# A change to a kernel

A Trainium2 kernel in raw Bass. Each change is traced through the code before it is run; then its result is given, and at the end why.

## The kernel

This version passes the check below. Parts that the changes do not touch are left out, as marked.

~~~python
import itertools
from contextlib import ExitStack
import concourse.bass as bass
from concourse import mybir
P = 128
T = 2048
N = 512
NCH = T // N
WD_AT = 38600
ARENA_W = WD_AT + 3 * 17 * P
NT = T // P
H, DK = 16, 8
# ... lines 13 to 19 left out
NS = 16
DI = 2
KC = 4
DTR = 8
E1, TOPK = 16, 8
NQ = NCH * NS
TURNS = NCH * (E1 + 1)
LAG = 4
LAST = NCH - 1
# ... lines 29 to 31 left out
def by_turn(*parts):
    table = {}
    for q, name, i in sorted(itertools.chain(*parts), key=lambda item: item[0]):
        table.setdefault(q, []).append((name, i))
    return table
SIDE_AT = {
    "pe": by_turn(chain("pe", [(5, "m_half"), (6, "m_out"), (7, "centre_x"), (8, "centreF"), (9, "varF"), (13, "g_router")]),
                  [(18, "Du0", 1), (19, "Du1", 1), (34, "Du0", 2), (50, "Du0", LAST), (51, "Du1", LAST)],
                  [(62, "g_router", 1), (45, "g_turn", 0), (NQ + 9, "g_turn", 1), (NQ + 15, "g_turn", 2), (NQ + 28, "g_turn", LAST)],
                  [(NQ + 8, "m_half", LAST), (NQ + 8, "m_out", LAST), (NQ + 11, "centreF", LAST), (NQ + 13, "varF", LAST), (NQ + 17, "g_router", LAST)]),
    "act": by_turn(chain("act", [(2, "y_copy"), (6, "gam"), (7, "sqF"), (9, "rsF"), (11, "modF"), (12, "g_act"), (12, "x_hi")]),
                   [(63, "g_act", 1), (46, "turned", 0), (NQ + 10, "turned", 1), (NQ + 16, "turned", 2), (NQ + 29, "turned", LAST)],
                   [(NQ + 11, "sqF", LAST), (NQ + 14, "rsF", LAST), (NQ + 16, "modF", LAST), (NQ + 18, "g_act", LAST), (NQ + 19, "x_hi", LAST)]),
    "dve": by_turn(chain("dve", [(10, "normF")]), [(NQ + 5, "gated", LAST), (NQ + 9, "x_mamba", LAST), (NQ + 15, "normF", LAST)],
                   [(start + k // pace, f"gating{k}", i) for i, (start, pace) in enumerate(((28, 1), (NQ + 1, 4), (NQ + 6, 1), (NQ + 20, 1))) for k in range(4)]),
    "pool": by_turn(chain("pool", [(1, "gated"), (7, "x_mamba"), (12, "x_lo")]), [(NQ + 20, "x_lo", LAST)]),
}
def side_names(name, i):
    if name.startswith("gating"):
        return G_LAST if name[-1] == "0" and i == LAST else G_STEPS[int(name[-1])]
    if name == "g_act" and i < LAST:
        return ["g_act", "g_one"]
    return SIDE_STEPS.get(name, [name])
# ... lines 55 to 62 stand in the diff
RAW_AT = {24 + 4 * k: k + 2 for k in range(WD_PARTS - 2)}
CARRY_TURNS = 2
GATE_PE = {1: [("gate0", 1)], 2: [("gate1", 1)], 3: [("gate0", 2)], 4: [("gate1a", 2)], 5: [("gate1", 2)],
           6: [("gate0a", 3)], 7: [("gate0", 3)], 8: [("gate1a", 3)], 9: [("gate1", 3)],
           10: [("z0", 2)], 11: [("z1", 2)], 12: [("z0", 3)], 13: [("z1", 3)], 14: [("z0", 1)], 15: [("z1", 1)]}
GATE_ACT = {1: ("gate", 0, 1), 2: ("gate", 1, 1), 3: ("gate", 0, 2), 5: ("gate", 1, 2), 7: ("gate", 0, 3), 9: ("gate", 1, 3),
            10: ("z", 0, 2), 11: ("z", 1, 2), 12: ("z", 0, 3), 13: ("z", 1, 3), 14: ("z", 0, 1), 15: ("z", 1, 1)}
STEP_POOL = {4: ("dtg_0", 1), 6: ("dtg_1", 1), 8: ("du_0", 1), 10: ("du_1", 1), 12: ("z0_full", 2), 14: ("z1_full", 2), 15: ("z0_full", 3), 16: ("z1_full", 3),
# ... lines 71 to 77 stand in the diff
       "dt_b0", "dt_b1", "D0", "D1", "cb0", "cb1"] + [f"cw{c}_{j}" for c in range(DI) for j in range(KC)] + \
    [f"A{c}_{n}" for c in range(DI) for n in range(NS)]
CORE = {"centre": P, "mean": P, "eye": P}
CST = {"head_sum": P, "gn_mean": P, "gn_centre": P, "reduce": 2 * 32, "spread": DK * P}
CSTB = {"iota": E0 * CAP, "tri": P, "ones": P, "rank": NT * E0, "seg": NT * E0, "iota_p": E0, "b_switch": NT * E0,
        "w_switch": E0, "b1": E0 * NF, "b2": E0 * P}
WC = {"diag": DI * P, "in": 2 * DI * P, "xp": DI * (DI * P + 3 * 2 * NS + 3 * DTR), "dtp": DI * P, "out": DI * P, "gate": E1, "g_bias": NT // NCH * E1}
BC3 = 3 * 2 * NS
XPW = DI * P + 3 * 2 * NS + 3 * DTR
DT3 = slice(BC3, BC3 + 3 * DTR)
WA = {"Wr": P, "Wk": P, "Wv": P, "Wg": P, "Wo": P, "wA": LORA, "wB": P, "w1": F, "w2": F}
def columns(widths):
    at, out = 0, {}
    for name, w in widths.items():
        out[name] = (at, w)
        at += w
    return out, at
# ... lines 95 to 115 left out
def sequences():
# ... lines 117 to 228 left out
    add(dve, [("kept_x", 0), ("kept_x", 1)], sums(0), places(3), one("xb_zero"), [("kept_x", 2)], sums(1), norm_e(0), [("kept_x", 3)], sums(2), norm_e(1), sums(3), conv(0, 0), norm_e(2), conv(1, 0), norm_e(3),
        conv(0, 1), conv(1, 1), one("dt_w"), conv(0, 2), rest(0), conv(1, 2), conv(0, 3), rest(1), conv(1, 3), one("a_neg", "st_zero"), rest(2), [("bc_hi", LAST), ("bc_r1", LAST), ("dt_hi", LAST), ("dt_parts", LAST)],
# ... lines 231 to 235 left out
    def y_names(q):
        j, y = divmod(q - LAG, NS)
        return ([("Du1", 2)] if (j, y) == (2, 0) else []) + [(f"y{y}_{c}", j) for c in range(DI)]
    for q in range(NQ + TURNS + LAG_E):
        i, n = divmod(q, NS)
        m = q - NQ
        mi, e = divmod(m, E1 + 1)
        if q < NQ:
            decs = [(f"dec{n}_0", i), (f"dec{n}_1", i)]
            act += decs
            if q in MID_AT:
                act.append(("bc_mid", MID_AT[q]))
            pe.append((f"b{n}", i))
            if q < LAG:
                pe += GATE_PE.get(q, [])
            if q == 0:
                pe += [("Du0", 0), ("Du1", 0)]
# ... lines 253 to 261 stand in the diff
            pe.append((f"hd{(m - LAG_E) % (E1 + 1)}", (m - LAG_E) // (E1 + 1)))
        if LAG <= q and q in GATE_PE:
            pe += GATE_PE[q]
        if q < NQ:
            side_add("pe", q)
        if q in GATE_ACT:
            kind, c, j = GATE_ACT[q]
            act += [(f"gate{c}_tanh", j), (f"gate{c}_two", j)] if kind == "gate" else [(f"z{c}_tanh", j), (f"z{c}_half", j), (f"z{c}_one", j)]
        side_add("act", q)
# ... lines 271 to 276 stand in the diff
            act.append((f"h_hi{(m - 1) % (E1 + 1)}", (m - 1) // (E1 + 1)))
        if q + 1 < NQ:
            dve.append((f"dbu{(q + 1) % NS}", (q + 1) // NS))
        if q < NQ:
            dve += [(f"st{n}_0", i), (f"st{n}_1", i)]
            pool += [(f"sc{n}_0", i), (f"sc{n}_1", i)]
            if q in STEP_POOL:
                pool.append(STEP_POOL[q])
            if q in LO_AT:
                pool.append(("bc_lo", LO_AT[q]))
            if n % CARRY_TURNS == CARRY_TURNS - 1:
                pool.append((f"carry{n // CARRY_TURNS}", i))
        side_add("dve", q)
        side_add("pool", q)
        if 0 <= m < TURNS:
            dve += [(f"hh{e}", mi)] + ([(f"hw{e}", mi)] if e < E1 else [])
            pool.append((f"h_lo{e}", mi))
            if mi and e == LAG_E + 1:
                dve.append(("x_out", mi - 1))
    dve.append(("x_out", NCH - 1))
# ... lines 297 to 305 left out
def build(nc, X_in, vec_in, core_in, cst_in, wA_in, wmod_in, cstB_in, wB1_in, wB2_in, wC_in, sel_in, wD_in, out):
# ... lines 307 to 321 left out
    with ctx:
        def sb(name, shape, dt=f32):
            return ctx.enter_context(nc.sbuf_tensor(name, shape, dt))
        def sem(name):
            return ctx.enter_context(nc.semaphore(name))
# ... lines 327 to 336 left out
        c_loaded = [sem(f"c_loaded{k}") for k in range(C_RING)]
        row_loaded = [sem(f"row_loaded{k}") for k in range(W_SLOTS)]
        wd_loaded = [sem(f"wd_loaded{k}") for k in range(WD_PARTS)]
        finished = {e: sem(f"{e}_done") for e in SEQ}
        order = {e: list(steps) for e, steps in SEQ.items()}
        def upto(step, i=0):
            engine, n = count[step, i]
            return finished[engine], n
        def done(step, i=0):
            engine, n = count[step, i]
            assert order[engine].pop(0) == (step, i), (step, i)
            return finished[engine], 1
        def turn(step, q):
            return upto(step.format(q % NS), q // NS)
        def column(step, q):
            return upto(step.format(ORDER[q % DK]), q // DK)
        def expert(step, q):
            return upto(step.format(q % (E1 + 1)), q // (E1 + 1))
        def weighted(q):
            return expert("hw{}" if q % (E1 + 1) < E1 else "hh{}", q)
        X = sb("x", [P, T])
        vec = sb("vec", [P, len(VEC)])
        core = sb("core", [P, core_n])
        mod = sb("mod", [P, 12])
        mtmp = sb("mtmp", [P, 24])
# ... lines 362 to 375 stand in the diff
            return vec[:, k:k + 1]
        def area(at, n):
            return ARENA[:, at:at + n]
        def CORE_(name):
            a, w = core_at[name]
            return core[:, a:a + w]
# ... lines 382 to 393 left out
        wd_flat = over_arena("wD", WD_AT, 3 * (E1 + 1) * P, f32r)
        SV = T + 1
        S = area(0, DK * SV).rearrange("p (v t) -> p v t", v=DK)
        H1 = area(0, T + 1)
        XX = area(1 * 2052, T)
        M0 = area(2 * 2052, T)
        M1 = area(3 * 2052, T)
        at = DK * SV
# ... lines 402 to 429 left out
        HT = over_arena("h_turned", WD_AT, 2 * T, f32r).rearrange("p (s t) -> p s t", s=2)
        OH1 = over_arena("onehot", WD_AT + 2 * T, T, f32r).rearrange("p (s c) -> p s c", s=2)
        YB = over_arena("y", WD_AT, 2 * E0 * P, f32r).rearrange("p (s e m) -> p s e m", s=2, e=E0)
        Y32 = area(33000, 2 * P).rearrange("p (s m) -> p s m", s=2)
        at = DK * SV + 7 * T
        BUF = area(at, E0 * CAP)
        HS = area(at + 1024, 2 * N).rearrange("p (s f t) -> p s f t", s=2, f=NF)
        small = lambda k: area(2780 + k * P, P)
        TOKEN_ROW = [small(k)[0:NT] for k in (7, 8)]
        small3 = lambda k: small(k).rearrange("p (t e) -> p t e", e=E0)
        tiny = lambda k: area(at + 3072 + k * NT, NT)
        ST = area(0, ST_RING * N).rearrange("p (k t) -> p k t", k=ST_RING)
        te_at, xbp_at, wide_at = 8200, 12296, 16400
        assert te_at + 2 * T <= xbp_at and xbp_at + DI * (T + 3) <= wide_at
        TE = area(te_at, T)
        HC = over_arena("layer_in", WD_AT + 2 * T, T, f32)
        tanh_at = [te_at + (2 + c) * N for c in range(DI)] + [WD_AT + E0 * 2 * P + k * N for k in range(4)]
        assert tanh_at[-1] + N <= WD_AT + 2 * T
        ZT = {(c, i): over_arena(f"z_tanh{c}_{i}", tanh_at[2 * (i - 1) + c], N, f32) for i in range(1, NCH) for c in range(DI)}
        XBP = area(xbp_at, DI * (T + 3)).rearrange("p (c t) -> p c t", c=DI)
        at = wide_at
        U, Z, DTG, DU = (area(at + j * DI * T, DI * T).rearrange("p (c t) -> p c t", c=DI) for j in range(4))
        at += 4 * DI * T
# ... lines 453 to 459 stand in the diff
        raw_at = prc_at + PR_RING * N
        assert raw_at + 2 * WD_STEP * P <= wide_at
        PRC = ring(area(prc_at, PR_RING * N), PR_RING)
        WRAW = ring(area(raw_at, 2 * WD_STEP * P), 2)
        R1 = area(place_at[0], T)
        DT_HI, DT_X, DT_WHI, DT_W = (over_arena(name, at_k, n, f32r)[DT3] for name, at_k, n in
                                     (("dt_hi", place_at[0], T), ("dt_x", wide_at + 4 * DI * T + C_RING * N, T), ("dt_w_hi", 2780, DI * P), ("dt_w", WD_AT + 3 * T, DI * P)))
        SPR0 = area(te_at, DI * N).rearrange("p (c t) -> p c t", c=DI)
        def step_size(c, i):
            return SPR0[:, c, :] if i == 0 else ch(DU[:, c, :], i)
        HD, TF = Z[:, 0, :], Z[:, 1, :]
# ... lines 471 to 480 stand in the diff
        DIAG = lambda c: WC_("diag")[:, c * P:(c + 1) * P]
        GAM = lambda i: ch(DTG[:, 0, :], i)
        WEIGHT = lambda i: TF[:, i * N + 128:i * N + 192]
# ... lines 484 to 493 stand in the diff
        def scores(i, k):
            return gate_bank(i, 64 * k, 64 * (k + 1))
        def ch(buf, i, off=0):
            return buf[:, i * N + off:(i + 1) * N + off]
        def half(h, i, rows=P):
            return ps[0:rows, (4 * h + i) * N:(4 * h + i + 1) * N]
        def bank(b, lo=0, hi=P):
            return ps[lo:hi, b * N:(b + 1) * N]
        modcol = lambda layer, k: mod[:, 6 * layer + k:6 * layer + k + 1]
        SA, CA, GA, SB_, CB, GB = range(6)
        block = ctx.enter_context(nc.Block())
        def bcast(col2, e):
            return col2.unsqueeze(2).to_broadcast([P, col2.shape[1], e])
# ... lines 507 to 510 left out
        def _(sp):
# ... lines 512 to 520 left out
            sp.dma_start(sel[:], sel_in).then_inc(wc_loaded, 16)
# ... lines 522 to 532 left out
            def keep_c_rows(i):
                sp.wait_ge(*upto("bc_r1", i))
                sp.dma_start(c_rows[i * NS:(i + 1) * NS, :], ch(R1, i)[NS:2 * NS]).then_inc(c_rows_kept, 16)
            def c_row(q):
# ... lines 537 to 539 left out
                if q >= C_RING:
                    sp.wait_ge(*turn("sc{}_1", q - C_RING))
                sp.dma_start(CBR[:, q % C_RING, :], c_rows[q:q + 1, :].partition_broadcast(P)).then_inc(c_loaded[q % C_RING], 16)
            def raw_weights(k):
                if k >= 2:
                    sp.wait_ge(*upto("w_lo", k - 2))
# ... lines 546 to 561 left out
            def weight_row(i, e):
                r = i * E1 + e
                if e == 0:
                    sp.wait_ge(*upto("g_turned", i))
                    sp.dma_start(rows[i * E1:(i + 1) * E1, :], WT[i]).then_inc(rows_kept, 16)
                    sp.wait_ge(rows_kept, 16 * (i + 1))
                if r == 0:
                    sp.wait_ge(*upto("w_lo", WD_PARTS - 1))
                elif r == 3:
                    sp.wait_ge(*upto(f"sc{NS - 1}_1", NCH - 1))
                if r >= W_SLOTS:
                    sp.wait_ge(*upto(f"hw{(r - W_SLOTS) % E1}", (r - W_SLOTS) // E1))
                sp.dma_start(ROW[r % W_SLOTS], rows[i * E1 + e:i * E1 + e + 1, :].partition_broadcast(P)).then_inc(row_loaded[r % W_SLOTS], 16)
# ... lines 575 to 582 left out
        def _(pe):
# ... lines 584 to 625 left out
            def gn_var(i):
                pe.wait_ge(*upto("gn_sq", i))
                pe.wait_ge(*(column("scan{}", (2 * DK - 1) if i == 0 else NR - 1) if i % 2 == 0 else upto("o", LAST - 1 + i // 2)))
# ... lines 629 to 696 left out
            for i in range(NCH + 1):
# ... lines 698 to 705 left out
                if i == 1:
                    pe.wait_ge(*upto("f_x_hi", LAST))
# ... lines 708 to 866 left out
            def y_sum(q):
# ... lines 868 to 870 left out
                for c in range(DI):
                    pe.wait_ge(*upto(f"sc{n}_{c}", i))
                    mm(bank(c + 2 * (i % 2)), CORE_("eye"), PRC[:, (2 * q + c) % PR_RING, :], start=False, stop=(n == NS - 1)).then_inc(*done(f"y{n}_{c}", i))
# ... lines 874 to 884 left out
            def centre_f(i):
# ... lines 886 to 889 left out
                else:
                    pe.wait_ge(*upto("g_turned", 1))
                    pe.wait_ge(*upto("x_mamba", i))
                    mm(b, CORE_("centre"), ch(X, i), start=True, stop=True).then_inc(*done("centreF", i))
            def var_f(i):
                pe.wait_ge(*upto("sqF", i))
                mm(bank(2 * (i % 2)), CORE_("mean"), ch(TF, i), start=True, stop=True).then_inc(*done("varF", i))
# ... lines 897 to 903 left out
            def g_turn(i):
# ... lines 905 to 907 left out
                elif i == 1:
                    pe.wait_ge(*upto("gated_1", LAST))
                elif i == 2:
# ... lines 911 to 920 left out
            def product(out, k, x, wait_lo, start=True, stop=True):
                for wp, xp, last in ((0, 0, False), (1, 0, False), (0, 1, True)):
                    if last and wait_lo:
                        pe.wait_ge(*upto(*wait_lo))
                    r = mm(out, w_parts[wp][:, k, :], x[xp], start=start and (wp, xp) == (0, 0), stop=stop and last)
                return r
            def down(m):
                i, e = divmod(m, E1 + 1)
# ... lines 929 to 948 stand in the diff
            for q in range(NQ):
                i, n = divmod(q, NS)
# ... lines 951 to 958 stand in the diff
                if q == 0:
# ... lines 960 to 974 stand in the diff
                if m < LAG - 1:
                    y_sum(NQ + m + 1 - LAG)
                if m >= LAG_E:
                    down(m - LAG_E)
        @block.scalar
        def _(act):
# ... lines 981 to 988 left out
            def rsqrt_of(k, h, buf, eps, waits, i):
                for w in waits:
                    act.wait_ge(*upto(w, i))
                A(ch(buf, i), half(h, i), ACT.Ln, bias=eps).then_inc(*done(f"ln{k}", i))
                act.wait_ge(*upto(f"ln{k}", i))
                A(ch(buf, i), ch(buf, i), ACT.Exp, scale=-0.5).then_inc(*done(f"rs{k}", i))
            def rsqrt(k, h, buf, eps, waits):
                for i in range(NCH):
                    rsqrt_of(k, h, buf, eps, waits, i)
# ... lines 998 to 1014 left out
            A(spread_r, C("spread"), ACT.Copy).then_inc(*done("spread_r"))
# ... lines 1016 to 1020 left out
            def gn_gates(i):
# ... lines 1022 to 1024 left out
                A(ch(V, i), ch(G, i), ACT.Copy, scale=col("gn_b")).then_inc(*done("gn_b_gate", i))
                act.wait_ge(*upto("gn_b_gate", i))
                A(ch(G, i), ch(G, i), ACT.Copy, scale=col("gn_w")).then_inc(*done("gn_w_gate", i))
            def v_hi(i):
                act.wait_ge(*upto("v_copy", i))
                A(ch(v_parts[:, 0, :], i), ch(V, i), ACT.Copy).then_inc(*done("v_hi", i))
            def r_copy(i):
                act.wait_ge(*upto("r", i))
                A(ch(R, i), half(0, i), ACT.Copy).then_inc(*done("r_copy", i))
# ... lines 1034 to 1046 left out
            for q in range(NR):
                i, v = q // DK, ORDER[q % DK]
                if q % DK == 0:
# ... lines 1050 to 1054 left out
                    A(bank(2 + i % 2), ch(DEC, i), ACT.Copy).then_inc(*done("decay_bank", i))
                if q == 0:
                    nc.scalar.preload_act_table_set("silu_and_others")
                if kv_aside(q):
# ... lines 1059 to 1061 left out
                    A(KVX[:, (q // KV_AHEAD) % 2, :], bank(4 + q % 4), ACT.Copy).then_inc(*done(f"spread_copy{v}", i))
                if 0 <= q - GATE_COLUMN < NCH:
                    act.wait_ge(*upto("g", q - GATE_COLUMN))
                    A(ch(G, q - GATE_COLUMN), bank(0), ACT.Silu).then_inc(*done("g_silu", q - GATE_COLUMN))
# ... lines 1066 to 1101 left out
            def f_hi(f, i):
# ... lines 1103 to 1105 left out
                A(f_parts[0][:, f, :], GEL[:, f, :], ACT.Copy).then_inc(*done(f"f_hi{f}", i))
# ... lines 1107 to 1121 left out
            def h_turned(q):
                act.wait_ge(*upto("h_turn", 4 * q + 3))
                A(ch(HT[:, 0, :], q), half(1, q), ACT.Copy).then_inc(*done("h_turned", q))
# ... lines 1125 to 1131 left out
            A(TOKEN_ROW[0], bank(1, 0, NT)[:, 2 * P:3 * P], ACT.Copy).then_inc(*done("slot_row"))
            act.wait_ge(*upto("scale_turn"))
            A(TOKEN_ROW[1], bank(2, 0, NT)[:, 2 * P:3 * P], ACT.Copy).then_inc(*done("scale_row"))
            act.wait_ge(*upto("dispatch", NT - 1))
            A(BUF[:, 0:N], bank(0), ACT.Copy).then_inc(*done("buf0"))
# ... lines 1137 to 1144 left out
            for e in range(E0):
                act.wait_ge(*upto("y_sum", e))
                A(YB[:, 0, e, :], Y32[:, e % 2, :], ACT.Copy).then_inc(*done("y_hi", e))
# ... lines 1148 to 1152 left out
            def xb_copy(i):
                for c in range(DI):
                    act.wait_ge(*upto(f"xb{c}", i))
                    A(XBP[:, c, i * N + 3:(i + 1) * N + 3], half(1 - c, i), ACT.Copy).then_inc(*done(f"xb{c}_copy", i))
                    A(half(1 - c, i), half(1 - c, i), ACT.Identity, scale=col(f"cw{c}_{KC - 1}"), bias=col(f"cb{c}")).then_inc(*done(f"xb{c}_scaled", i))
# ... lines 1158 to 1161 left out
            A(ABASE[:], vec[:, a0:a0 + DI * NS], ACT.Exp).then_inc(*done("a_exp"))
# ... lines 1163 to 1173 left out
            def proj_out(i):
                act.wait_ge(*upto("bc", i))
                A(ch(BC, i), half(1, i, BC3), ACT.Copy, scale=col("b_rows")[0:BC3]).then_inc(*done("bc_hi", i))
                A(ch(DT_HI, i), half(1, i)[DT3], ACT.Copy, scale=col("x_sign")[DT3]).then_inc(*done("dt_hi", i))
            def u(i):
                for c in range(DI):
                    act.wait_ge(*upto(f"conv{c}_{KC - 2}", i))
                    A(ch(U[:, c, :], i), half(1 - c, i), ACT.Silu).then_inc(*done(f"u{c}", i))
            def z_silu(c):
                act.wait_ge(*upto(f"z{c}", 0))
                A(ch(Z[:, c, :], 0), half(c, 0), ACT.Silu).then_inc(*done(f"z{c}_silu", 0))
            def bc_mid(i):
                act.wait_ge(*upto("bc_r1", i))
                A(ch(BC, i)[0:64], ch(R1, i)[0:64], ACT.Copy).then_inc(*done("bc_mid", i))
            def gate_tanh(c, i):
                act.wait_ge(*upto(f"gate{c}", i))
                A(ch(DTG[:, c, :], i), half(c, 0) if i == 0 else bank(2 + c), ACT.Tanh, scale=0.5).then_inc(*done(f"gate{c}_tanh", i))
                if i:
                    act.wait_ge(*upto(f"gate{c}_tanh", i))
                    A(ch(DTG[:, c, :], i), ch(DTG[:, c, :], i), ACT.Identity, bias=col("two")).then_inc(*done(f"gate{c}_two", i))
# ... lines 1194 to 1197 left out
            def z_parts(c, i):
                act.wait_ge(*upto(f"z{c}", i))
                A(ZT[c, i], bank(2 + c), ACT.Tanh, scale=0.5).then_inc(*done(f"z{c}_tanh", i))
                A(ch(Z[:, c, :], i), bank(2 + c), ACT.Copy, scale=0.5).then_inc(*done(f"z{c}_half", i))
# ... lines 1202 to 1205 left out
            A(DT_WHI, WC_("dtp")[DT3], ACT.Copy, scale=col("w_sign")[DT3]).then_inc(*done("dt_w_hi"))
# ... lines 1207 to 1223 left out
            def sq_f(i):
                act.wait_ge(*upto("centreF", i))
                A(ch(TF, i), bank(2 * (i % 2) + 1), ACT.Square).then_inc(*done("sqF", i))
            def rs_f(i):
# ... lines 1228 to 1230 left out
                A(ch(TF, i), bank(2 * (i % 2)), ACT.Ln, bias=col("eps5")).then_inc(*done("lnF", i))
                act.wait_ge(*upto("lnF", i))
                A(ch(TF, i), ch(TF, i), ACT.Exp, scale=-0.5).then_inc(*done("rsF", i))
                if i == NCH - 1:
                    nc.scalar.preload_act_table_set("silu_and_others")
            def y_copy(i):
                for c in range(DI):
                    act.wait_ge(*upto(f"y{NS - 1}_{c}", i))
                    A(ch(U[:, c, :], i), bank(c + 2 * (i % 2)), ACT.Copy).then_inc(*done(f"y_copy_{c}", i))
            def gam(i):
                act.wait_ge(*upto("m_out", i))
                A(GAM(i), bank(2 * (i % 2)), ACT.Copy, scale=modcol(1, GA)).then_inc(*done("gam", i))
            def mod_f(i):
                act.wait_ge(*upto("normF", i))
                A(ch(HD, i), ch(HD, i), ACT.Identity, scale=modcol(1, CB), bias=modcol(1, SB_)).then_inc(*done("modF", i))
# ... lines 1246 to 1253 left out
            def x_hi(i):
                act.wait_ge(*upto("modF", i))
                A(ch(x_parts[:, 0, :], i), ch(HD, i), ACT.Copy).then_inc(*done("x_hi", i))
            act.wait_ge(*upto("a_neg"))
            def decays(q):
                i, n = divmod(q, NS)
                if q == 0:
                    act.wait_ge(*upto("sp_1", LAST))
                for c in range(DI):
                    if q:
                        act.wait_ge(*turn(f"st{{}}_{c}", q - 1))
                    if n == 0:
                        act.wait_ge(*upto(f"dtg_{c}", i))
                    A(bank(6 + c), ch(DTG[:, c, :], i), ACT.Exp,
                      scale=ABASE[:, c * NS + n:c * NS + n + 1]).then_inc(*done(f"dec{n}_{c}", i))
                if q in MID_AT:
                    bc_mid(MID_AT[q])
            def split(k):
                act.wait_ge(wd_loaded[k], 16)
                if k == 0:
                    act.wait_ge(*upto("bc_lo", LAST))
                A(w_parts[0][:, wd_part(k), :], raw_part(k), ACT.Copy).then_inc(*done("w_hi", k))
            def turned(i):
                act.wait_ge(*upto("g_turn", i))
                if i:
                    act.wait_ge(*upto(f"y{NS - 1}_1", NCH - 1))
                A(WT[i], bank(TURN_BANK[i], 0, E1), ACT.Copy).then_inc(*done("g_turned", i))
            side = {"y_copy": y_copy, "gam": gam, "sqF": sq_f, "rsF": rs_f, "modF": mod_f, "g_act": g_act, "x_hi": x_hi, "turned": turned}
            def side_work(q):
                if q in GATE_ACT:
                    kind, c, i = GATE_ACT[q]
                    (gate_tanh if kind == "gate" else z_parts)(c, i)
                for name, j in SIDE_AT["act"].get(q, ()):
# ... lines 1287 to 1309 stand in the diff
        @block.vector
        def _(dve):
            tt, ts, stt = nc.vector.tensor_tensor, nc.vector.tensor_scalar, nc.vector.scalar_tensor_tensor
            red = nc.vector.tensor_reduce
            dve.wait_ge(*upto("c_exp"))
            ts(mtmp[:, 2:4], mtmp[:, 0:2], 1.0, None, ALU.add).then_inc(*done("c_one"))
# ... lines 1316 to 1318 left out
            tt(mtmp[:, 4:6], mtmp[:, 0:2], vec[:, VEC.index("c0"):VEC.index("c1") + 1], ALU.mult).then_inc(*done("c_silu"))
            def norm_of(k, h, dst, buf, layer, scale, shift, i):
                dve.wait_ge(*upto(f"rs{k}", i))
                tt(ch(dst, i), half(h, i), ch(buf, i), ALU.mult).then_inc(*done(f"norm{k}", i))
                dve.wait_ge(*upto(f"norm{k}", i))
                ts(ch(dst, i), ch(dst, i), modcol(layer, scale), modcol(layer, shift), ALU.mult, ALU.add).then_inc(*done(f"mod{k}", i))
            def norm(k, h, dst, buf, layer, scale, shift):
                for i in range(NCH):
                    norm_of(k, h, dst, buf, layer, scale, shift, i)
            def norm_a(i):
                dve.wait_ge(*upto("rsA", i))
                tt(ch(HLN, i), half(0, i), ch(T1, i), ALU.mult).then_inc(*done("normA", i))
# ... lines 1331 to 1357 left out
            tt(m3[:, :, 2], s3, a3, ALU.mult).then_inc(*done("mod_gate"))
# ... lines 1359 to 1363 left out
            def xx(i):
                dve.wait_ge(*upto("normB", i))
                tt(ch(XX, i), ch(H1, i), ch(H1, i, 1), ALU.subtract).then_inc(*done("xx", i))
# ... lines 1367 to 1386 left out
            def bonus(i):
                dve.wait_ge(*upto("head_ruk", i))
                tt(ch(BONUS, i), bank(1), ch(V, i), ALU.mult).then_inc(*done("bonus", i))
            dve.wait_ge(*upto("mix_g", LAST))
            nc.vector.memset(S[:, :, 0:1], 0.0).then_inc(*done("s_zero"))
            dve.wait_ge(*upto("s_zero"))
            def kv(q):
                i, v = q // DK, ORDER[q % DK]
                dve.wait_ge(*upto(f"spread{v}", i))
                tt(bank(4 + q % 4), bank(4 + q % 4), ch(K, i), ALU.mult).then_inc(*done(f"kv{v}", i))
            def o(i):
                dve.wait_ge(*upto(f"reduce{ORDER[-1]}", i))
                tt(ch(O, i), bank(i % 2), ch(BONUS, i), ALU.add).then_inc(*done("o", i))
# ... lines 1400 to 1424 left out
            def x1(i):
                dve.wait_ge(*upto("wo", i))
                tt(ch(HLN, i), half(1, i), ch(HLN, i), ALU.add).then_inc(*done("x1", i))
# ... lines 1428 to 1448 left out
            def f_lo(f, i):
# ... lines 1450 to 1452 left out
                tt(f_parts[1][:, f, :], GEL[:, f, :], f_parts[0][:, f, :].bitcast(f32), ALU.subtract).then_inc(*done(f"f_lo{f}", i))
            for i in range(NCH + 1):
                if i < NCH:
                    f_lo(1, i)
                if i:
                    b = half(0, i - 1)
                    dve.wait_ge(*upto("down3", i - 1))
                    tt(b, b, ch(HLN, i - 1), ALU.add).then_inc(*done("ffn_sum", i - 1))
# ... lines 1461 to 1479 left out
            step("r_logit", tt, flat(0), ps[:, 0:NT * E0], CB_("b_switch"), ALU.add, waits=[("router",)])
# ... lines 1481 to 1487 left out
            def h_turned_lo(i):
                dve.wait_ge(*upto("h_turned", i))
                tt(ch(HT[:, 1, :], i), half(1, i), ch(HT[:, 0, :], i).bitcast(f32), ALU.subtract).then_inc(*done("h_turned_lo", i))
# ... lines 1491 to 1534 left out
            for e in range(E0):
                for j in range(3):
                    if j == 2:
# ... lines 1538 to 1540 left out
                        tt(Y32[:, e % 2, :], bank(2 + e % 2)[:, 0:P], CB_("b2")[:, e * P:(e + 1) * P], ALU.add).then_inc(*done("y_sum", e))
# ... lines 1542 to 1545 left out
                tt(YB[:, 1, e, :], Y32[:, e % 2, :], YB[:, 0, e, :].bitcast(f32), ALU.subtract).then_inc(*done("y_lo", e))
# ... lines 1547 to 1549 left out
            def moe_sums(i):
                dve.wait_ge(*upto("kept_x", i))
                dve.wait_ge(*upto(f"combine{E0 - 1}", i))
                tt(ch(HB, i), half(0, i), ch(HB, i), ALU.add).then_inc(*done("moe_sum", i))
# ... lines 1554 to 1556 left out
            def norm_e(i):
                dve.wait_ge(*upto("rsE", i))
                tt(ch(HC, i), half(1, i), ch(TE, i), ALU.mult).then_inc(*done("normE", i))
            def bc_r1(i):
                dve.wait_ge(*upto("bc_hi", i))
                tt(ch(R1, i)[0:BC3], half(1, i, BC3), ch(BC, i), ALU.subtract).then_inc(*done("bc_r1", i))
# ... lines 1563 to 1568 left out
            def conv(c, i):
                dve.wait_ge(*upto(f"xb{c}_scaled", i))
                for j in range(KC - 1):
                    if j:
                        dve.wait_ge(*upto(f"conv{c}_{j - 1}", i))
                    stt(half(1 - c, i), XBP[:, c, i * N + j:(i + 1) * N + j], col(f"cw{c}_{j}"), half(1 - c, i),
                        ALU.mult, ALU.add).then_inc(*done(f"conv{c}_{j}", i))
# ... lines 1576 to 1607 left out
            dve.wait_ge(*upto("bc", LAST))
            ts(ch(BC, LAST), half(1, LAST, BC3), col("b_rows")[0:BC3], None, ALU.mult).then_inc(*done("bc_hi", LAST))
            bc_r1(LAST)
            ts(ch(DT_HI, LAST), half(1, LAST)[DT3], col("x_sign")[DT3], None, ALU.mult).then_inc(*done("dt_hi", LAST))
            dt_parts(LAST)
            for c in range(DI):
                dve.wait_ge(*upto(f"sp_{c}", 0))
                stt(ch(DTG[:, c, :], 0), ch(DTG[:, c, :], 0), 2.0, step_size(c, 0), ALU.add, ALU.mult).then_inc(*done(f"dtg_{c}", 0))
            def dbu(q):
                i, n = divmod(q, NS)
                dve.wait_ge(*upto(f"b{n}", i))
                if n == 0:
                    dve.wait_ge(*upto("du_1", i))
# ... lines 1621 to 1627 stand in the diff
                stt(ch(X, i), bank(2 * (i % 2)), modcol(1, GA), ch(X, i), ALU.mult, ALU.add).then_inc(*done("x_mamba", i))
            def norm_f(i):
                dve.wait_ge(*upto("rsF", i))
                tt(ch(HD, i), bank(2 * (i % 2) + 1), ch(TF, i), ALU.mult).then_inc(*done("normF", i))
            def gated(i):
                for c in range(DI):
                    dve.wait_ge(*upto(f"y{NS - 1}_{c}", i))
                    tt(ch(U[:, c, :], i), bank(c + 2 * (i % 2)), ch(Z[:, c, :], i), ALU.mult).then_inc(*done(f"gated_{c}", i))
            dbu(0)
            def states(q):
                i, n = divmod(q, NS)
                for c in range(DI):
                    k = 2 * n + c
                    dve.wait_ge(*upto(f"dec{n}_{c}", i))
                    dve.wait_ge(*upto(f"dbu{n}", i))
                    if q >= ST_RING // DI:
                        dve.wait_ge(*carried(q - ST_RING // DI))
                    nc.vector.tensor_tensor_scan(ST[:, k % ST_RING, :], bank(6 + c), DBU[:, (2 * q + c) % DBU_RING, :], CARRY[:, k:k + 1],
                                                 ALU.mult, ALU.add).then_inc(*done(f"st{n}_{c}", i))
            def carried(q):
                i, n = divmod(q, NS)
                return upto(f"carry{n // CARRY_TURNS}", i)
# ... lines 1650 to 1658 left out
            def gate_top(i):
                dve.wait_ge(*upto("g_score" if i < LAST else "g_half", i))
                tt(SELECT(i), scores(i, 0), WC_("g_bias"), ALU.add).then_inc(*done("g_sel", i))
# ... lines 1662 to 1678 left out
            side = {"normF": norm_f, "gated": gated, "x_mamba": x_mamba,
# ... lines 1680 to 1683 left out
            for q in range(NQ):
                if q + 1 < NQ:
                    dbu(q + 1)
                states(q)
                side_work(q)
            def x_out(i):
                dve.wait_ge(*upto(f"hd{E1}", i))
                dve.wait_ge(*upto("x_mamba", i))
                stt(ch(X, i), bank(hd_bank(i)), modcol(1, GB), ch(X, i), ALU.mult, ALU.add).then_inc(*done("x_out", i))
            for q in range(TURNS):
                i, e = divmod(q, E1 + 1)
                k = q % 2
                side_work(NQ + q)
                dve.wait_ge(*upto(f"silu{e}", i))
# ... lines 1698 to 1710 stand in the diff
        @block.gpsimd
        def _(pool):
            mul = lambda o, a, b: nc.gpsimd.tensor_tensor(o, a, b, ALU.mult)
            nc.gpsimd.memset(H1[:, 0:1], 0.0).then_inc(*done("h1_zero"))
            for i in range(NCH):
                pool.wait_ge(*upto("v_hi", i))
# ... lines 1717 to 1760 left out
            def bc_lo(i):
                pool.wait_ge(*upto("bc_mid", i))
                nc.gpsimd.tensor_tensor(ch(BC, i)[0:32], ch(R1, i)[0:32], ch(BC, i)[0:32], ALU.subtract).then_inc(*done("bc_lo", i))
            def dtg(c, i):
                pool.wait_ge(*upto(f"gate{c}_two", i))
                mul(ch(DTG[:, c, :], i), ch(DTG[:, c, :], i), step_size(c, i)).then_inc(*done(f"dtg_{c}", i))
            def du(c, i):
# ... lines 1768 to 1770 left out
                mul(ch(DU[:, c, :], i), ch(U[:, c, :], i), step_size(c, i)).then_inc(*done(f"du_{c}", i))
# ... lines 1772 to 1781 left out
            def x_mamba(i):
                pool.wait_ge(*upto("centreF", i))
                nc.gpsimd.tensor_tensor(ch(X, i), GAM(i), ch(X, i), ALU.add).then_inc(*done("x_mamba", i))
            def times_c(q):
                i, n = divmod(q, NS)
                for c in range(DI):
                    pool.wait_ge(*upto(f"st{n}_{c}", i))
                    pool.wait_ge(c_loaded[q % C_RING], 16 * (q // C_RING + 1))
                    if q >= LAG:
                        pool.wait_ge(*turn(f"y{{}}_{c}", q - LAG))
                    mul(PRC[:, (2 * q + c) % PR_RING, :], ST[:, (2 * q + c) % ST_RING, :], CBR[:, q % C_RING, :]).then_inc(*done(f"sc{n}_{c}", i))
            def x_lo(i):
                pool.wait_ge(*upto("x_hi", i))
                nc.gpsimd.tensor_tensor(ch(x_parts[:, 1, :], i), ch(HD, i), ch(x_parts[:, 0, :], i).bitcast(f32), ALU.subtract).then_inc(*done("x_lo", i))
            def split(k):
                pool.wait_ge(*upto("w_hi", k))
                nc.gpsimd.tensor_tensor(w_parts[1][:, wd_part(k), :], raw_part(k), w_parts[0][:, wd_part(k), :].bitcast(f32),
                                        ALU.subtract).then_inc(*done("w_lo", k))
            def carry(q):
                i, n = divmod(q, NS)
                k, w = 2 * (n + 1 - CARRY_TURNS), 2 * CARRY_TURNS
                nc.gpsimd.tensor_copy(CARRY[:, k:k + w], ST[:, k % ST_RING:k % ST_RING + w, N - 1]).then_inc(*done(f"carry{n // CARRY_TURNS}", i))
            side = {"gated": gated, "x_mamba": x_mamba, "x_lo": x_lo}
# ... lines 1805 to 1807 left out
            for q in range(NQ):
# ... lines 1809 to 1817 left out
                if q in LO_AT:
                    bc_lo(LO_AT[q])
                if q % CARRY_TURNS == CARRY_TURNS - 1:
                    carry(q)
                side_work(q)
            for q in range(TURNS):
# ... lines 1824 to 1832 stand in the diff
    import numpy as np
    import concourse.bacc as bacc
    from concourse.bass_utils import run_bass_kernel_spmd
    a = {k: np.asarray(v) for k, v in inputs.items()}
    def by_value(w, axis):
        s = w.shape
# ... lines 1839 to 1890 left out
    core = np.concatenate([c[n].astype(np.float32) for n in CORE], 1)
# ... lines 1892 to 1900 left out
    sel = np.zeros((3, 2 * NS, NS, P), np.float32)
    sel[:, np.arange(NS), np.arange(NS)] = 1
    sel = sel.reshape(96, NS, P).astype(bf)
# ... lines 1904 to 1907 left out
    for name, v in arrays.items():
        arrays[name] = v = np.ascontiguousarray(v)
        aps.append(nc.dram_tensor(f"in_{name}", v.shape, mybir.dt.from_np(v.dtype), kind="ExternalInput").ap())
# ... lines 1911 to 1914 left out
~~~

## The check

Each version is built for the chip and then run in the instruction-level simulator with its race detector on. The run must end, and the outputs must be finite and agree with the reference within bounds. A version can fail by a data race, a semaphore race, a deadlock, NaN or inf, wrong values, a read of memory that it has not written, or a refusal by the build. The simulator fills memory that was never written with NaN and refuses most reads of bytes that still belong to an earlier tile.

## Change 1, to the kernel above

~~~diff
--- before.py
+++ after.py
@@ -55,8 +55,9 @@
 TURN_BANK = (2, 3, 1, 1)
 GATE_BANK = (1, 0, 1, 3)
 TAKEN = -2.7182817e38
-LAG_E = 3
-W_SLOTS = 8
+LAG_E = 4
+H_PARTS = LAG_E + 1
+W_SLOTS = 7
 H_RING = 3
 WD_PARTS, WD_STEP = 9, 6
 SPLIT_AT = {18 + 4 * k: k for k in range(WD_PARTS)}
@@ -71,7 +72,14 @@
              17: ("dtg_0", 2), 20: ("dtg_1", 2), 21: ("du_0", 2), 24: ("du_1", 2), 25: ("z0_full", 1), 28: ("z1_full", 1),
              29: ("dtg_0", 3), 32: ("dtg_1", 3), 36: ("du_0", 3), 40: ("du_1", 3)}
 MID_AT, LO_AT = {0: 1, 1: 2, 2: 3}, {3: 1, 5: 2, 7: 3}
-C_RING, DBU_RING, PR_RING, ST_RING = 4, 6, 2 * LAG, 8
+C_RING, DBU_RING, PR_RING, ST_RING = 4, 4, 2 * LAG, 8
+EARLY_AT = {31: 0, 32: 1, 33: 2, 34: 3, 35: 4, 36: 5, 37: 6, 38: 7, 40: 8, 41: 9, 42: 10, 45: 11, 47: 12, 49: 13, 51: 14, 52: 15, 54: 16, 60: 17}
+EARLY = len(EARLY_AT)
+ONE_BANK = 30
+def b_bank(q):
+    return 4 + q % 2 if q < ONE_BANK else 4
+def b_before(q):
+    return next((p for p in range(q - 1, -1, -1) if b_bank(p) == b_bank(q)), None)
 ROUTE_SCALE = 2.826
 VEC = ["ln1_w", "mu_r", "mu_k", "mu_v", "mu_w", "mu_g", "w0", "u", "gn_w", "gn_b", "ln2_w",
        "c0", "c1", "b_rows", "eps5", "eps6", "two", "one", "x_low", "x_sign", "w_low", "w_sign",
@@ -253,9 +261,9 @@
         else:
             side_add("pe", q)
             if 0 < m < TURNS:
-                pe += ([(f"hg{e}", mi)] if m > 1 else []) + [(f"hu{e}", mi)]
+                pe += ([(f"hg{e}", mi)] if m >= EARLY else []) + [(f"hu{e}", mi)]
         if m == 0:
-            pe += [("hg0", 0)] + y_names(q) + [("hg1", 0)] + y_names(q + 1) + [("hu0", 0)]
+            pe += [("hu0", 0)] + y_names(q) + y_names(q + 1)
         elif LAG <= q < NQ + LAG - 1:
             pe += y_names(q + (m > 0))
         if m >= LAG_E:
@@ -271,6 +279,10 @@
         if q in SPLIT_AT:
             act.append(("w_hi", SPLIT_AT[q]))
             pool.append(("w_lo", SPLIT_AT[q]))
+        if q in EARLY_AT:
+            j, early = divmod(EARLY_AT[q], E1 + 1)
+            pe.append((f"hg{early}", j))
+            act.append((f"hg_copy{early}", j))
         if 0 <= m < TURNS:
             act.append((f"silu{e}", mi))
         if 1 <= m <= TURNS:
@@ -362,14 +374,17 @@
         wC = sb("wC", [P, wc_n])
         sel = sb("sel", [96, NS, P], bf16)
         BC = sb("bc", [96, T], bf16)
+        ASIDE = sb("aside", [P, 2 * N])
         CARRY = sb("carry", [P, DI * NS])
         ABASE = sb("abase", [P, DI * NS])
         with nc.sbuf_tensor("arena", [P, WD_AT], f32) as ARENA:
             pass
         def over_arena(name, at, n, dt):
             assert at + n <= ARENA_W, (name, at + n)
-            with nc.sbuf_tensor(f"below_{name}", [P, at], f32), nc.sbuf_tensor(name, [P, n], dt) as t:
-                return t[:]
+            with ExitStack() as below:
+                if at:
+                    below.enter_context(nc.sbuf_tensor(f"below_{name}", [P, at], f32))
+                return below.enter_context(nc.sbuf_tensor(name, [P, n], dt))[:]
         ps = ctx.enter_context(nc.psum_tensor("ps", [P, 8 * N], f32))
         def col(name):
             k = VEC.index(name)
@@ -453,7 +468,6 @@
         ring = lambda buf, s: buf.rearrange("p (s t) -> p s t", s=s)
         CBR = ring(area(at, C_RING * N), C_RING)
         DBU = ring(area(at + C_RING * N, DBU_RING * N), DBU_RING)
-        assert at + (C_RING + DBU_RING) * N <= WD_AT
         WM = 3 * (E1 + 1)
         whi_at = ST_RING * N
         prc_at = whi_at + WM * P
@@ -471,10 +485,21 @@
         x_parts = over_arena("x_parts", wide_at, 2 * T, f32r).rearrange("p (s t) -> p s t", s=2)
         w_parts = [w.rearrange("p (k m) -> p k m", k=WM) for w in (over_arena("w_hi", whi_at, WM * P, f32r), wd_flat)]
         at = 16400 + 2 * DI * T
-        HWP = over_arena("h_parts", at, 8 * N, f32r).rearrange("p (s r t) -> p s r t", s=2, r=4)
-        at += DI * T
-        HH, HW, SG = (ring(area(at + k * H_RING * N, n * N), n) for k, n in enumerate((H_RING, H_RING, 2)))
-        assert at + (2 * H_RING + 2) * N <= wide_at + 4 * DI * T
+        rings_at = wide_at + 4 * DI * T
+        tail_at = rings_at + (C_RING + 6) * N
+        assert tail_at + N <= WD_AT
+        chunk_of = lambda buf, c, i: buf[:, c, i * N:(i + 1) * N]
+        slot_at = lambda buf, c, i: wide_at + (2 if buf is DTG else 3) * DI * T + c * T + i * N
+        H_HI = [over_arena(f"h_hi{r}", a, N, f32r) for r, a in enumerate([0, N, 2 * N, 3 * N, slot_at(DU, 1, LAST)])]
+        H_LO = [over_arena(f"h_lo{r}", a, N, f32r) for r, a in enumerate([4 * N, 5 * N, 6 * N, 7 * N, slot_at(DTG, 1, LAST)])]
+        SG = [DBU[:, k, :] for k in range(2)]
+        HW = [DBU[:, 2, :], DBU[:, 3, :], chunk_of(DU, 0, LAST)]
+        assert len(H_HI) == len(H_LO) == H_PARTS and len(HW) == H_RING
+        GATED = [chunk_of(DU, 0, 0), chunk_of(DU, 1, 0), chunk_of(DTG, 1, 0), chunk_of(DTG, 0, 0), chunk_of(DU, 0, 1), chunk_of(DU, 1, 1), chunk_of(DTG, 1, 1),
+                 ASIDE[:, 0:N], ASIDE[:, N:2 * N], HD[:, 0:N], area(rings_at + (C_RING + 4) * N, N), area(rings_at + (C_RING + 5) * N, N),
+                 chunk_of(DTG, 0, 1), TF[:, 0:N], chunk_of(DU, 0, 2), chunk_of(DU, 1, 2), chunk_of(DTG, 1, 2), chunk_of(DTG, 0, 2)]
+        assert len(GATED) == EARLY
+        GAM_SLOT = {3: 0, 12: 1, 17: 2}
         wd_part = lambda k: slice(k * WD_STEP, min((k + 1) * WD_STEP, WM))
         part_of = lambda k: k // WD_STEP
         raw_part = lambda k: WRAW[:, k % 2, 0:(wd_part(k).stop - wd_part(k).start) * P].rearrange("p (k m) -> p k m", m=P)
@@ -484,10 +509,9 @@
         LEFT = lambda i: TF[:, i * N + 192:i * N + 256]
         INVERSE = lambda i: TF[:, i * N + 256:i * N + 260]
         SELECT = lambda i: TF[:, i * N + 320:i * N + 384]
-        rings_at = wide_at + 4 * DI * T
         row_at = [raw_at + k * N for k in range(3)] + [rings_at + k * N for k in range(W_SLOTS - 3)]
         ROW = [area(a, N) for a in row_at]
-        WT = [area(a, N)[0:E1] for a in (rings_at + (C_RING + DBU_RING) * N, prc_at, prc_at + N, prc_at + 2 * N)]
+        WT = [area(a, N)[0:E1] for a in (tail_at, prc_at, prc_at + N, prc_at + 2 * N)]
         hd_bank = lambda i: 2 * (i % 2)
         def gate_bank(i, lo, hi):
             return bank(GATE_BANK[i])[:, lo:hi]
@@ -929,20 +953,24 @@
                 if e == 0:
                     pe.wait_ge(*(upto("x_out", i - 2) if i >= 2 else upto("lnF", LAST) if i else upto("g_w", 1)))
                 pe.wait_ge(*upto(f"h_hi{e}", i))
-                product(bank(hd_bank(i)), 3 * e + 2, [HWP[:, p, m % 4, :] for p in range(2)], (f"h_lo{e}", i),
+                product(bank(hd_bank(i)), 3 * e + 2, [H_HI[m % H_PARTS], H_LO[m % H_PARTS]], (f"h_lo{e}", i),
                         start=(e == 0), stop=(e == E1)).then_inc(*done(f"hd{e}", i))
             def gate_product(m):
                 i, e = divmod(m, E1 + 1)
                 pe.wait_ge(*upto("x_lo", i))
-                if i == 0:
-                    pe.wait_ge(*upto("w_lo", part_of(3 * e + 2)))
-                if m < 2:
-                    pe.wait_ge(*turn("dbu{}", NQ - 2 + m))
+                if m < EARLY:
+                    pe.wait_ge(*upto("w_lo", part_of(3 * e)))
+                if m < EARLY:
+                    pe.wait_ge(*(expert("hg_copy{}", m - 1) if m else turn("dbu{}", ONE_BANK - 1)))
+                elif m < EARLY + 2:
+                    pe.wait_ge(*(expert("hg_copy{}", EARLY - 1) if m % 2 else turn("dbu{}", NQ - 1)))
                 else:
                     pe.wait_ge(*expert("silu{}", m - 2))
-                product(bank(4 + m % 2), 3 * e, [ch(x_parts[:, p, :], i) for p in range(2)], None).then_inc(*done(f"hg{e}", i))
+                product(bank(4 + m % 2 if m >= EARLY else 5), 3 * e, [ch(x_parts[:, p, :], i) for p in range(2)], None).then_inc(*done(f"hg{e}", i))
             def up_product(m):
                 i, e = divmod(m, E1 + 1)
+                if m == 0:
+                    pe.wait_ge(*upto("w_lo", WD_PARTS - 1))
                 pe.wait_ge(*(weighted(m - 2) if m >= 2 else upto(f"st{NS - 1}_{m}", NCH - 1)))
                 product(bank(6 + m % 2), 3 * e + 1, [ch(x_parts[:, p, :], i) for p in range(2)], None).then_inc(*done(f"hu{e}", i))
             pe.wait_ge(*upto("sp_1", 1))
@@ -951,8 +979,8 @@
                 if n == 0:
                     pe.wait_ge(*upto("bc_lo", i))
                 if q >= 2:
-                    pe.wait_ge(*turn("dbu{}", q - 2))
-                mm(bank(4 + q % 2), sel[:, n, :], BC[:, i * N:(i + 1) * N], start=True, stop=True).then_inc(*done(f"b{n}", i))
+                    pe.wait_ge(*turn("dbu{}", b_before(q)))
+                mm(bank(b_bank(q)), sel[:, n, :], BC[:, i * N:(i + 1) * N], start=True, stop=True).then_inc(*done(f"b{n}", i))
                 if q >= LAG:
                     y_sum(q - LAG)
                 gates(q)
@@ -960,15 +988,15 @@
                     d_u(0, 0)
                     d_u(1, 0)
                 side_work(q)
+                if q in EARLY_AT:
+                    gate_product(EARLY_AT[q])
             side_work(NQ)
-            gate_product(0)
+            up_product(0)
             y_sum(NQ - LAG)
-            gate_product(1)
             y_sum(NQ - LAG + 1)
-            up_product(0)
             for m in range(1, TURNS + LAG_E):
                 side_work(NQ + m)
-                if 1 < m < TURNS:
+                if EARLY <= m < TURNS:
                     gate_product(m)
                 if m < TURNS:
                     up_product(m)
@@ -1287,23 +1315,37 @@
                     side[name](j)
                 if q in SPLIT_AT:
                     split(SPLIT_AT[q])
+            def gate_copy(m):
+                i, e = divmod(m, E1 + 1)
+                act.wait_ge(*upto(f"hg{e}", i))
+                if m in GAM_SLOT:
+                    act.wait_ge(*upto("x_mamba", GAM_SLOT[m]))
+                A(GATED[m], bank(5), ACT.Copy).then_inc(*done(f"hg_copy{e}", i))
             for q in range(NQ):
                 decays(q)
                 side_work(q)
+                if q in EARLY_AT:
+                    gate_copy(EARLY_AT[q])
             nc.scalar.preload_act_table_set("silu_and_others")
             def h_hi(q):
                 i, e = divmod(q, E1 + 1)
                 act.wait_ge(*upto(f"hw{e}" if e < E1 else f"hh{e}", i))
-                if q >= 4:
-                    act.wait_ge(*expert("hd{}", q - 4))
-                A(HWP[:, 0, q % 4, :], (HW if e < E1 else HH)[:, q % H_RING, :], ACT.Copy).then_inc(*done(f"h_hi{e}", i))
+                if q >= H_PARTS:
+                    act.wait_ge(*expert("hd{}", q - H_PARTS))
+                elif q < 4:
+                    act.wait_ge(*upto(f"sc{NS - ST_RING // DI + q // 2}_{q % 2}", LAST))
+                A(H_HI[q % H_PARTS], HW[q % H_RING], ACT.Copy).then_inc(*done(f"h_hi{e}", i))
             for q in range(TURNS):
                 i, e = divmod(q, E1 + 1)
                 side_work(NQ + q)
-                act.wait_ge(*upto(f"hg{e}", i))
-                if q >= 2:
-                    act.wait_ge(*expert("hh{}", q - 2))
-                A(SG[:, q % 2, :], bank(4 + q % 2), ACT.Silu).then_inc(*done(f"silu{e}", i))
+                if q < EARLY:
+                    act.wait_ge(*upto(f"hg_copy{e}", i))
+                    A(GATED[q], GATED[q], ACT.Silu).then_inc(*done(f"silu{e}", i))
+                else:
+                    act.wait_ge(*upto(f"hg{e}", i))
+                    if q >= EARLY + 2:
+                        act.wait_ge(*expert("hh{}", q - 2))
+                    A(SG[q % 2], bank(4 + q % 2), ACT.Silu).then_inc(*done(f"silu{e}", i))
                 if q:
                     h_hi(q - 1)
             h_hi(TURNS - 1)
@@ -1621,7 +1663,7 @@
                 if q >= DBU_RING // DI:
                     dve.wait_ge(*turn("st{}_1", q - DBU_RING // DI))
                 a = (DI * q) % DBU_RING
-                tt(DBU[:, a:a + DI, :], bank(4 + q % 2).unsqueeze(1).to_broadcast([P, DI, N]), DU[:, :, i * N:(i + 1) * N],
+                tt(DBU[:, a:a + DI, :], bank(b_bank(q)).unsqueeze(1).to_broadcast([P, DI, N]), DU[:, :, i * N:(i + 1) * N],
                    ALU.mult).then_inc(*done(f"dbu{n}", i))
             def x_mamba(i):
                 dve.wait_ge(*upto("m_out", i))
@@ -1698,13 +1740,12 @@
                 dve.wait_ge(*upto(f"hu{e}", i))
                 if q >= H_RING:
                     dve.wait_ge(*expert("h_lo{}", q - H_RING))
-                h = q % H_RING
-                tt(bank(6 + k) if e < E1 else HH[:, h, :], bank(6 + k), SG[:, k, :], ALU.mult).then_inc(*done(f"hh{e}", i))
+                tt(bank(6 + k) if e < E1 else HW[q % H_RING], bank(6 + k), GATED[q] if q < EARLY else SG[k], ALU.mult).then_inc(*done(f"hh{e}", i))
                 if e < E1:
                     dve.wait_ge(*upto(f"hh{e}", i))
                     r = i * E1 + e
                     dve.wait_ge(row_loaded[r % W_SLOTS], 16 * (r // W_SLOTS + 1))
-                    tt(HW[:, h, :], bank(6 + k), ROW[r % W_SLOTS], ALU.mult).then_inc(*done(f"hw{e}", i))
+                    tt(HW[q % H_RING], bank(6 + k), ROW[r % W_SLOTS], ALU.mult).then_inc(*done(f"hw{e}", i))
                 if i and e == LAG_E + 1:
                     x_out(i - 1)
             x_out(NCH - 1)
@@ -1824,9 +1865,9 @@
                 i, e = divmod(q, E1 + 1)
                 side_work(NQ + q)
                 pool.wait_ge(*upto(f"h_hi{e}", i))
-                if q >= 4:
-                    pool.wait_ge(*expert("hd{}", q - 4))
-                nc.gpsimd.tensor_tensor(HWP[:, 1, q % 4, :], (HW if e < E1 else HH)[:, q % H_RING, :], HWP[:, 0, q % 4, :].bitcast(f32),
+                if q >= H_PARTS:
+                    pool.wait_ge(*expert("hd{}", q - H_PARTS))
+                nc.gpsimd.tensor_tensor(H_LO[q % H_PARTS], HW[q % H_RING], H_HI[q % H_PARTS].bitcast(f32),
                                         ALU.subtract).then_inc(*done(f"h_lo{e}", i))
         assert not any(order.values()), {k: v[:3] for k, v in order.items()}
 def kernel(**inputs):
~~~

### Trace

1. Hunks in order.
- Constants: `LAG_E` 3→4, `H_PARTS` = 5, `W_SLOTS` 8→7, so seven `row_loaded` semaphores.
- `DBU_RING` 6→4. `EARLY_AT` has 18 turns, and `b_bank`/`b_before` move the B rows to bank 4 alone from q=30.
- `sequences()`: 18 `hg` and `hg_copy` steps move into the scan. `hu0` now comes before y(60) and y(61).
- Allocation: `ASIDE` [P, 1024] f32. `over_arena` allows at=0.
- Layout: HWP and HH go. `H_HI` and `H_LO` lie over columns 0..4095 plus two chunks of DU and DTG. SG and HW lie in DBU and DU. `GATED` has 18 slots.
- ROW has four slots in the rings area. `WT[0]` is at `tail_at`.
- PE `down`, `gate_product`, `up_product`, the `b` matmul and the tail.
- ACT `gate_copy`, `h_hi`, silu; DVE `dbu`, `hh`, `hw`; Pool `h_lo`.

2. Space. The arena is 38600 + 6528 = 45128 columns, or 180512 B. The other tensors in the printed list are X 8192, vec 68·4 = 272, core 1536, mod and mtmp 144, wC 2112·4 = 8448 at four bytes, sel 4096, BC 4096, ASIDE 4096, CARRY and ABASE 256. The sum is 211648 B. The Trainium skill's SBUF page gives about 208 KiB usable, so about 1,200 B remain. `tail_at` = 32784 + 5120 = 37904, and +512 = 38416 ≤ 38600, so the assert holds.

3. B-row banks. Does one bank break the rotation? At q=30 `b_before` is 28; at q=31 it is 30; at q=63 it is 62. At q=29 the bank is 5, its last use there. `gate_product(0)` runs at q=31 and waits `turn("dbu{}", ONE_BANK - 1)`, dbu(29), so bank 5 is free. Products 1 to 17 wait on the preceding `hg_copy`. m=18 uses bank 4 after dbu(63), m=19 bank 5 after `hg_copy` 17, and m=20 waits silu 18. Closed.

4. Can these waits form a cycle? ACT at q runs decays(q), which waits st(q-1), then `gate_copy`, which waits the `hg` PE issues at q after b(q). b(q) needs dbu(q-1), which needs st(q-3). All lead to earlier turns. Weights: m=16 at q=54 has 3e=48, part 8, split at 18+32 = 50; m=11 at q=45 has part 5, split at 38. The pieces precede their readers. The sequence order also agrees: `hg` after PE side work, `hg_copy` after `w_hi`.

5. DBU with four slots: dbu(q) uses slots 2q mod 4 and the next, and waits `st{}_1` of q-2. dbu(63) uses slots 2 and 3 after st(61). Closed by `turn("st{}_1", q - DBU_RING // DI)`.

6. GATED slots against their old readers.
- m=4, q=35, DU chunk 1: last read by dbu(31); ACT has waited st(34). Chunk 2 at q=51 follows dbu(47) the same way.
- m=3, 12, 17 lie on GAM chunks 0, 1, 2: `GAM_SLOT` adds the `x_mamba` wait.
- m=9 is HD chunk 0: last read by x_lo(0), which `gate_product` waits on.
- m=13, q=49, is TF chunk 0, which holds gating 0's results: `turned` 0 at q=46 on ACT waits `g_turn` 0, the transpose that follows the weights.
- m=10, 11 are at 36880 and 37392, past the four DBU slots and past DT_X, which ends at 34832+2048 = 36880.
All closed by the printed lines.

7. ROW: three slots at `raw_at`, four over CBR. r=0..2 wait `w_lo` 8; r=3 waits `sc15_1`, LAST, so all CBR reads are over. r≥7 waits `hw` of r-7. Counts use `W_SLOTS` on both sides. Closed.

8. H_HI over the ST ring. In the last chunk, k = 2n+c mod 8 gives n=12 slots 0,1; n=13 slots 2,3; n=14 slots 4,5; n=15 slots 6,7. `H_HI[0..3]` are exactly slots 0..3. The new wait is `upto(f"sc{NS - ST_RING // DI + q // 2}_{q % 2}", LAST)`: sc12_0, sc12_1, sc13_0, sc13_1. Do only the `sc` multiplies read those slots? No: `carry(q)` copies `ST[:, k % ST_RING:k % ST_RING + w, N - 1]`. At q=61, n=13, k = 2·(14-2) = 24, w = 4, it reads column 511 of slots 0..3. It is issued with no test for the last chunk, after sc13_1 in Pool's order, as the sequence also lists it (`carry6`, 3).

9. Is `h_hi(0)` ordered behind carry6 by another path? Its wait reaches sc12_0 on Pool's counter, four steps or more short of carry6. It also waits hw0, hence hh0, hence hu0 and silu0.
- hu0 waits `w_lo` 8 (Pool turn 50) and st15_0.
- st15 waits `carried(59)`: n=11, carry5. Its decays wait st(62), and dbu(63) waits st(61).
- PE's preceding y_sum(59) waits sc of turn 59. `up_product(0)` is now issued before y_sum(60) and y_sum(61), so those bring nothing to hu0.
- silu0 and silu1 come from `GATED`, whose copies waited x_lo, `w_lo` 0 and bank 5.
- row r=0 waits only `g_turned` 0, `rows_kept` and `w_lo` 8; the sc15_1 wait begins at r=3. SP's queue order around it is left out, but r=0 cannot need r=3's wait unless SP puts something later first.
The printed listed side work at NQ and NQ+1 adds only gating of chunk 1. No wait seen reaches carry6.

10. `h_hi(1)`: hu1 follows y_sum(61), so sc13_1 is done, but carry6 comes after sc13_1. Still unordered. `h_hi(2)`: hu2 follows y_sum(62), which waits sc14 behind carry6 on Pool's counter; closed. `h_hi(3)` closes through row 3's sc15_1. So only H_HI[0] and H_HI[1] overlap carry6's read unordered, at columns 511 and 1023.

11. H_LO[0..3] over slots 4..7: Pool itself writes them after its own sc and carry7, same partitions on the same core, in its queue. H_LO[4] on DTG 1 LAST follows h_hi(4). HW[2] on DU 0 LAST follows dbu(63) through hu, st15. HW[0], HW[1] on DBU 2, 3: hw0 follows hu0, and hw1 follows hu1, which waits st15_1. SG at q≥18 is long after the scans. Five H parts: `hd` of q-5 guards both writers.

12. Weighing: banks, rings, GATED reuse and space close on printed waits. What remains is ACT's write of H_HI[0] and H_HI[1] against Pool's carry6 read of the same ST column. Values would not suffer, as the last chunk's carry is not used again, and in time the copy may well be done first; but nothing printed orders the pair. The forecast is a data race report, with doubt only for hidden SP or Pool lines or a detector that judges by actual times.

Verdict before the run: it fails with a data race (chance of passing: 24 in 100).

### Result

The version failed with a data race.

~~~text
RaceCondition: Single-core race (core 0)
WRITE(arena) without proper synchronization with prior op READ(arena) which is PE instruction #300, but this WRITE is only synchronized with PE instructions through #288.
Prior Instruction I-1023 :  PE Matmult out=[dt.float32@ps_set+3200:[[4096, 128], [1, 128]]] in=[dt.float32@core_set+256:[[384, 128], [1, 128]], dt.float32@arena_set+27784:[[38600, 128], [1, 128]]] start_tensor_calc=True stop_tensor_calc=True is_transpose=True tile_size=(128, 128) tile_position=(0, 0)  update:S[pe_done]++1
Current Instruction I-4666 : DVE TensorScalarPtr wait:S[dve_done]>=172 out=[dt.float32@arena_set+27792:[[38600, 128], [1, 16]]] in=[dt.float32@arena_set+27744:[[38600, 128], [1, 16]], -128, 1024] op0=AluOpType.mult reverse0=False op1=AluOpType.add reverse1=False apply_transpose=False is_tensor_scalar_addr=False is_scalar_tensor_tensor=False is_tensor_tensor_scan=False negate_second_output=False  update:S[dve_done]++1
~~~

## Trying a fix

The message names a DVE write of 16 columns at arena 27792, read from 27744, and a PE transpose (#300) still reading 128 columns from 27784; the write is ordered only behind PE #288. The address comes from `tiny = lambda k: area(at + 3072 + k * NT, NT)`, which looks `at` up when called. The change removed the last `at += DI * T` with `HWP`, so `at` ends at 24592 instead of 28688: 24592 + 3072 + 5·16 = 27744, and k = 8 gives 27792. The rows thus slid from 31760 into a buffer (likely `HB`) being transposed. The repair restores the final `at`; binding the defining value 30728 would choose a place never checked. Trace steps 8 to 10 also found `carry6` unordered before `H_HI[0]` and `H_HI[1]`; that wait is mended too.

~~~diff
--- before.py
+++ after.py
@@ -485,5 +485,5 @@
         x_parts = over_arena("x_parts", wide_at, 2 * T, f32r).rearrange("p (s t) -> p s t", s=2)
         w_parts = [w.rearrange("p (k m) -> p k m", k=WM) for w in (over_arena("w_hi", whi_at, WM * P, f32r), wd_flat)]
-        at = 16400 + 2 * DI * T
+        at = 16400 + 3 * DI * T
         rings_at = wide_at + 4 * DI * T
         tail_at = rings_at + (C_RING + 6) * N
@@ -1334,5 +1334,5 @@
                     act.wait_ge(*expert("hd{}", q - H_PARTS))
                 elif q < 4:
-                    act.wait_ge(*upto(f"sc{NS - ST_RING // DI + q // 2}_{q % 2}", LAST))
+                    act.wait_ge(*upto(f"carry{(NS - ST_RING // DI + 1) // CARRY_TURNS}", LAST))
                 A(H_HI[q % H_PARTS], HW[q % H_RING], ACT.Copy).then_inc(*done(f"h_hi{e}", i))
             for q in range(TURNS):
~~~

`tiny` returns to 31760 + 16k, the place the passing kernel used, and no printed later line takes an address from `at`. The wait on `carry6` follows `sc12` and `sc13` in Pool's order, so it keeps the old cover and adds the column copy; Pool reaches it without needing any `h_hi`, so no cycle arises. No space or count changes. The remaining doubt is a reader in left-out lines of a region the new `GATED` or H slots reuse. Chance of passing: 77 in 100.

The patched version failed with a data race.

~~~text
RaceCondition: Single-core race (core 0)
WRITE(h_lo0) without proper synchronization with prior op READ(arena) which is Pool instruction #273, but this WRITE is only synchronized with Pool instructions through #272.
Prior Instruction I-7055 :  PL TensorTensor wait:S[pe_done]>=522 out=[dt.float32@arena_set+12672:[[38600, 128], [1, 512]]] in=[dt.float32@arena_set+2048:[[38600, 128], [1, 512]], dt.float32@arena_set+33808:[[38600, 128], [1, 512]]] op=AluOpType.mult  update:S[pool_done]++1
Current Instruction I-7070 :  PL TensorTensor wait:S[act_done]>=454 out=[dt.float32r@h_lo0_set:[[512, 128], [1, 512]]] in=[dt.float32@arena_set+35856:[[38600, 128], [1, 512]], dt.float32@h_hi0_set:[[512, 128], [1, 512]]] op=AluOpType.subtract  update:S[pool_done]++1
~~~

### A second try, on top of the first

The first fault is gone, and another one that it hid now shows; the trace's step 11 had closed it wrongly by Pool's queue order. Pool #273 reads arena 2048 to 2559, slot 4 of `ST`, as the product `sc14_0`. `h_lo0` writes those bytes, since `H_LO[0]` lies at 4·N, and is ordered only behind Pool #272. That is `carry6`, the step before `sc14_0`, reached through `h_hi0`. The change's new `H_LO` list moved the writer there and gave it no wait on Pool's own readers. Slots 4 to 7 are read by `sc14`, `sc15` and last by `carry7`, which copies column 511 of all four. The four first writes need a wait on `carry7`; a wait on `sc` steps alone would leave that copy open.

~~~diff
--- before.py
+++ after.py
@@ -1868,4 +1868,6 @@
                 if q >= H_PARTS:
                     pool.wait_ge(*expert("hd{}", q - H_PARTS))
+                elif q < 4:
+                    pool.wait_ge(*upto(f"carry{NS // CARRY_TURNS - 1}", LAST))
                 nc.gpsimd.tensor_tensor(H_LO[q % H_PARTS], HW[q % H_RING], H_HI[q % H_PARTS].bitcast(f32),
                                         ALU.subtract).then_inc(*done(f"h_lo{e}", i))
~~~

`carry7` of the last chunk ends Pool's reads of slots 4 to 7 and stands earlier in Pool's own queue, so the wait is always met and covers `sc14` and `sc15` too. `H_LO[4]` is reached through `h_hi4`, behind ACT's waits on `dtg_1`. Another same-engine reuse, `HW[0]` over `DBU`, follows a self-wait on `hh0`. What remains is a later pair in tail turns not yet reached, or left-out lines. Chance of passing: 77 in 100.

The patched version passed the check.

The run confirms the patch; the patched version was not run on a chip. The patch cures both reported races: scratch returns to its old columns, and Pool's first four H_LO writes follow `carry7`. That `HB` is the overwritten buffer is a guess at left-out lines. No run tested the `carry6` wait alone. The waits for q = 1 to 3 repeat cover from q = 0, so `q == 0` would do. The `carry7` wait gives the check the order it asks for within Pool; it is not shown that a chip needs it for these operands.

## Why change 1 failed

The deciding rule is the message's: a write must be synchronized with the prior read. The address comes from the code, where a lambda reads `at` when it is called. Before the change the final `at += DI * T` kept that scratch clear of this read. On a chip too, the engines run in parallel ordered only by semaphores, as the Trainium skill's architecture page states, so DVE could overwrite columns before PE reads them (not run).

The second race has the same rule within one engine: the check does not take Pool's queue order as proof that an earlier read has completed, so a later Pool write needs a wait that covers it. Before the change the low parts lay in `HWP`, at the old DTG columns, clear of the `ST` ring. All these operands span the same partitions from the first, so each core meets its own share of both instructions in order; no wrong value on a chip is claimed for this pair.

The trace in hindsight. The forecast of a data race was right, but by a wrong cause: the message names PE and DVE over moved scratch, not ACT over carry6. Step 12's "What remains is ACT's write of H_HI[0] and H_HI[1]" is false, for two other pairs remained. Step 1 saw "HWP and HH go", but no step followed the `at` that stayed.

Step 11 let Pool's queue order stand for a wait before the `H_LO` writes; the first try's run refuted it, and the patched version makes Pool wait on `carry7`.

The carry6 overlap of steps 8 to 10 was never reported by a run, as its wait went in with the first patch; step 9 leaned on SP lines left out. The patched version lacks that fault: ACT waits on carry (16 − 4 + 1) // 2 = 6 before the first four `h_hi` writes. Step 6's weights transpose also rests on left-out lines. The space sum, 211648 B, recounts correctly.

To carry over. When a change removes or keeps an assignment to a layout variable such as `at`, find every lambda that reads it when called and recompute those addresses with its final value, against buffers of earlier phases too. When a buffer moves over a ring, list every reader of each slot, the writer's own engine included, and see that a wait, direct or through other waits, covers each.
